# A change to a kernel

A Trainium2 kernel in raw Bass. Each change is traced through the code before it is run; then its result is given, and at the end why.

## The inputs

From the reference program:

~~~python
kernel_name = 'mk_gnn_resnorm_d4_gnn_r32_1c2ccd'
~~~

The reference program's inputs, by name, type and shape:

~~~text
x: float32 [50000, 64]
src: int32 [50000]
dst: int32 [50000]
edge_type_8: int32 [50000]
edge_weight1: float32 [50000, 1]
L1_gnn_W: float32 [8, 64, 64]
L2_gnn_eW1: float32 [129, 128]
L2_gnn_eb1: float32 [128]
L2_gnn_eW2: float32 [128, 128]
L2_gnn_eb2: float32 [128]
L2_gnn_nW1: float32 [192, 128]
L2_gnn_nb1: float32 [128]
L2_gnn_nW2: float32 [128, 64]
L2_gnn_nb2: float32 [64]
L3_gnn_W1: float32 [64, 64]
L3_gnn_b1: float32 [64]
L3_gnn_W2: float32 [64, 64]
L3_gnn_b2: float32 [64]
L3_gnn_W_emb: float32 [64, 64]
L3_gnn_b_emb: float32 [64]
~~~

## The kernel

This version passes the check below. Parts that the changes do not touch are left out, as marked.

~~~python
import itertools
import numpy as np
import concourse.bass as bass
from concourse import mybir
from contextlib import ExitStack
F32 = mybir.dt.float32
F16 = mybir.dt.float16
BF16 = mybir.dt.bfloat16
I32 = mybir.dt.int32
U16 = mybir.dt.uint16
ALU = mybir.AluOpType
ACT = mybir.ActivationFunctionType
# ... lines 13 to 15 left out
D = 64
HID = 128
REL = 8
QUAD = 4
QUADS = 98
ROUNDS = QUADS // 2
QE = QUAD * P
# ... lines 23 to 25 left out
NR = P * T
# ... lines 27 to 37 left out
GS = 16
GROUPS = 49
STEPS = GS * GROUPS
BL = 8
BH = 49
BANKS = 49
RING = 4
SLOTS = 8
UNIT = 28
# ... lines 47 to 50 left out
HELD = 128
BATCHES = T // SLOTS
HS = GS // 2
HOTS = 3
AHEAD = 64
XR = 8
XCHUNKS = 7
KS = STEPS // 7
WHELD = 64
WSLOTS = WHELD // SLOTS
# ... lines 61 to 76 left out
def chunk_of(table, c):
    return table[0:NR, :].rearrange("(p t) f -> p (t f)", p=P)[:, bass.ds(c * CW, CW)]
def prepare(nc, K, src, dst, rel, ew, x, xp):
    with ExitStack() as ctx:
        def sb(name, shape, dt=F32):
            return ctx.enter_context(nc.sbuf_tensor(f"pre_{name}", shape, dt))
        sems = []
        def sem(name):
            sems.append(ctx.enter_context(nc.semaphore(f"pre_{name}")))
            return sems[-1]
        lists = (("src", src, PADKEY), ("dst", dst, PADKEY), ("rel", rel, 0), ("ew", ew, 0))
        raw = [sb(f"raw_{n}", [QUADS, QE], F32 if n == "ew" else I32) for n, _, _ in lists]
        rawf = [sb(f"rawf_{n}", [QUADS, QE]) for n, _, _ in lists[0:3]] + raw[3:4]
        highi = sb("highi", [P, QUAD, QUADS], I32)
        below = sb("below", [P, QUAD, QUADS])
        iotai = sb("iotai", [P, STEPS], I32)
        slotsi = sb("slotsi", [P, QUAD], I32)
        bucketi = sb("bucketi", [P, BL], I32)
# ... lines 95 to 108 left out
        def _(pool):
# ... lines 110 to 122 left out
            nc.gpsimd.iota(iotai[:, :], [[1, STEPS]], base=0, channel_multiplier=0).then_inc(s_const, 1)
# ... lines 124 to 139 left out
        def _(dve):
# ... lines 141 to 159 left out
            nc.vector.tensor_scalar(K["batch"][:, :], iotai[:, 0:BATCHES], float(SLOTS * P), float(SLOTS * P),
                                    ALU.mult, ALU.add)
            nc.vector.tensor_scalar(K["ending"][:, :], iotai[0:1, 0:BATCHES], float(SLOTS), float(SLOTS - 1),
                                    ALU.mult, ALU.add)
            v = 0
            for n, name in enumerate(("src", "dst", "rel", "ew")):
# ... lines 166 to 168 left out
                if n < 2:
                    high, low = K["high_" + name], K["low_" + name]
                    dve.wait_ge(s_v, v)
                    nc.vector.tensor_scalar(highi[:, :, :], K[name][:, :, :], 1.0 / T, 0.5 / T,
                                            ALU.mult, ALU.add).then_inc(s_v, 1)
# ... lines 174 to 176 left out
                    nc.vector.scalar_tensor_tensor(out=low[:, :, :], in0=high[:, :, :],
                                                   scalar=float(-T), in1=K[name][:, :, :],
                                                   op0=ALU.mult, op1=ALU.add).then_inc(s_v, 1)
# ... lines 180 to 185 left out
                    nc.vector.scalar_tensor_tensor(out=low[:, :, :], in0=below[:, :, :],
                                                   scalar=float(T), in1=low[:, :, :],
                                                   op0=ALU.mult, op1=ALU.add).then_inc(s_v, 1)
# ... lines 189 to 207 left out
class Sorter:
    def __init__(self, nc, K, label, order, name, payload, listing):
        self.nc, self.K, self.label, self.order = nc, K, label, order
# ... lines 211 to 213 left out
    def sem(self, name):
        if name not in self.s:
            self.s[name] = self.K["semaphore"](f"order_{name}")
        return self.s[name]
    def forget(self):
        self.s = {}
    def digits(self, sb):
        self.lowi = sb("lowi", [P, T], I32)
        self.bhi = sb("bhi", [P, T], I32)
        self.bli = sb("bli", [P, T], I32)
# ... lines 224 to 226 left out
    def histogram(self, sb, part_h, part_l, work, p_h, p_j, p_s):
# ... lines 228 to 230 left out
        self.prior = sb("prior", [BH, T, BL], I32)
        self.passed = self.prior[:, :, :].rearrange("p t l -> p (t l)").bitcast(BF16).rearrange(
            "p (l k) -> p l k", l=BL)
        self.upper = work[0:BH, :].bitcast(I32).rearrange("p (t l) -> p t l", l=BL)
        self.total = sb("total", [BH, BL])
        self.row = sb("row", [BH, 1])
        self.base = sb("base", [BH, 1])
        self.ends = sb("ends", [BH, BL])
        self.starts = sb("starts", [BH, BL])
        self.endi = sb("endi", [BH, BL], I32)
        self.tilei = sb("tilei", [BH, BL], I32)
        self.lastb = sb("lastb", [BH, BL])
        self.groupi = sb("groupi", [BH, 3], I32)
# ... lines 244 to 246 left out
        self.donei = sb("donei", [1, BATCHES], I32)
        self.clipped = sb("clipped", [1, STEPS], I32)
        self.within = sb("within", [1, STEPS], I32)
        self.steps_i = sb("steps_i", [1, STEPS])
    def placing(self, sb, tile_high, unit_low, p_k, p_ht, p_v):
        self.tile_high, self.unit_low = tile_high, unit_low
        self.p_k, self.p_ht, self.p_v = p_k, p_ht, p_v
        self.place = sb("place", [P, T, 4], I32)
        self.target = sb("target", [P, T], I32)
# ... lines 256 to 261 left out
        self.posi = sb("posi", [P, UNIT], I32)
        self.tile = sb("tile", [P, UNIT], I32)
        self.lane = sb("lane", [P, UNIT], I32)
    def step(self, dve, op):
        self.n += 1
        op.then_inc(self.sem("pre"), 1)
        dve.wait_ge(self.sem("pre"), self.n)
    def dve_digits(self, dve):
# ... lines 270 to 272 left out
        nc.vector.tensor_copy(self.low16[:, :], self.low).then_inc(self.sem("pre"), 1)
        nc.vector.tensor_scalar(self.bhi[:, :], self.lowi[:, :], 3, None, ALU.logical_shift_right
                                ).then_inc(self.sem("pre"), 1)
        self.n += 2
        self.step(dve, nc.vector.tensor_scalar(self.bli[:, :], self.lowi[:, :], BL - 1, None, ALU.bitwise_and))
        nc.vector.tensor_copy(self.bhb[:, :], self.bhi[:, :]).then_inc(self.sem("pre"), 1)
# ... lines 279 to 310 left out
    def dve_prefix(self, dve):
        nc, K = self.nc, self.K
        dve.wait_ge(self.sem("counts"), PARTS)
        self.step(dve, nc.vector.tensor_reduce(self.total[:, :], self.counts.rearrange("p t l -> p l t"),
                                               AX.X, ALU.add))
        nc.vector.tensor_reduce(self.row[:, :], self.total[:, :], AX.X, ALU.add).then_inc(self.sem("row"), 1)
    def pe_base(self, pe):
        pe.wait_ge(self.sem("row"), 1)
        self.nc.tensor.matmul(self.p_s[0:BH, 0:1], self.K["after"][0:BH, 0:BH], self.row[:, :],
                              start=True, stop=True).then_inc(self.sem("base"), 1)
    def dve_starts(self, dve):
        nc, K = self.nc, self.K
        dve.wait_ge(self.sem("base"), 1)
        self.step(dve, nc.vector.tensor_copy(self.base[:, :], self.p_s[0:BH, 0:1]))
        self.step(dve, nc.vector.tensor_tensor_scan(self.ends[:, :], K["ones"][0:BH, 0:BL], self.total[:, :],
                                                    self.base[:, 0:1], ALU.mult, ALU.add))
        self.step(dve, nc.vector.tensor_tensor(self.starts[:, :], self.ends[:, :], self.total[:, :], ALU.subtract))
        nc.vector.tensor_copy(self.prior[:, 0, :], self.starts[:, :]).then_inc(self.sem("pre"), 1)
        self.n += 1
        for l in range(BL):
            nc.vector.tensor_tensor_scan(self.prior[:, 1:T, l], K["ones"][0:BH, 0:T - 1], self.counts[:, 0:T - 1, l],
                                         self.starts[:, l:l + 1], ALU.mult, ALU.add).then_inc(self.sem("pre"), 1)
        self.n += BL
        dve.wait_ge(self.sem("pre"), self.n)
    def dve_split(self, dve):
# ... lines 336 to 338 left out
        self.step(dve, nc.vector.tensor_scalar(self.upper, self.prior[:, :, :], 255, None, ALU.bitwise_and))
        nc.vector.tensor_copy(prior16[:, :, 1, :], self.upper).then_inc(self.sem("prior"), 1)
    def dve_passed(self, dve):
        nc, K = self.nc, self.K
        self.step(dve, nc.vector.tensor_scalar(self.endi[:, :], self.ends[:, :], -1.0, 0.0, ALU.add, ALU.max))
        self.step(dve, nc.vector.tensor_scalar(self.tilei[:, :], self.endi[:, :], 7, None, ALU.logical_shift_right))
        self.step(dve, nc.vector.tensor_tensor(self.lastb[:, :], self.tilei[:, :], K["bucket"][0:BH, :], ALU.add))
        self.step(dve, nc.vector.tensor_copy(self.endi[:, :], self.lastb[:, :]))
        nc.vector.tensor_scalar(self.groupi[:, 0:1], self.endi[:, BL - 1:BL], 4, None, ALU.logical_shift_right
                                ).then_inc(self.sem("pre"), 1)
# ... lines 349 to 351 left out
        nc.vector.tensor_scalar(self.group[:, :], self.groupi[:, :], 1.0, None, ALU.add).then_inc(self.sem("group"), 1)
# ... lines 353 to 364 left out
                             K["ident"][0:BH, 0:BH], start=True, stop=True)
        for l in range(BL):
            mm = nc.tensor.matmul(self.p_steps[0:1, 128:128 + BATCHES], K["ones"][0:BH, 0:1], self.begun[:, l, :],
                                  start=l == 0, stop=l == BL - 1)
        mm.then_inc(self.sem("pgroup"), 1)
        pe.wait_ge(self.sem("passed"), BL)
        for half in range(2):
            for l in range(BL):
                mm = nc.tensor.matmul(self.p_j[half][:, 0:T], K["ones16"][0:BH, 0:P],
                                      self.passed[:, l, half * T:(half + 1) * T], start=l == 0, stop=l == BL - 1)
            mm.then_inc(self.sem("pj"), 1)
    def dve_table(self, dve):
        nc, K, order = self.nc, self.K, self.order
        dve.wait_ge(self.sem("pgroup"), 1)
        nc.vector.tensor_copy(order["banks"][0:1, 0:BANKS], self.p_steps[0:1, 192:192 + BANKS])
        if "halves" in order:
            nc.vector.tensor_copy(order["half_banks"][0:1, :, :], self.p_steps[0:1, 256:384].rearrange(
                "p (k m) -> p m k", k=2)[:, 0:BANKS, :])
        self.step(dve, nc.vector.tensor_scalar(self.done[:, :], self.p_steps[0:1, 128:128 + BATCHES], float(T - 1), None,
                                               ALU.min))
        self.step(dve, nc.vector.tensor_tensor(self.donei[:, :], self.done[:, :], K["ending"][:, :], ALU.add))
        self.step(dve, nc.vector.tensor_scalar(self.donei[:, :], self.donei[:, :], 4, None, ALU.logical_shift_right))
        nc.vector.tensor_scalar(order["used"][0:1, 0:BATCHES], self.donei[:, :], 1.0, None, ALU.add)
        for half in range(2):
            dve.wait_ge(self.sem("pj"), half + 1)
            part = slice(half * T, (half + 1) * T)
            self.step(dve, nc.vector.tensor_copy(order["keys"][:, part], self.p_j[half][:, 0:T]))
        steps_j = order["keys"]
        nc.vector.tensor_scalar(self.clipped[:, :], steps_j[0:1, :], float(T - 1), None, ALU.min
                                ).then_inc(self.sem("pre"), 1)
        self.n += 1
        self.step(dve, nc.vector.tensor_tensor(self.steps_i[:, :], K["iota"][0:1, :], steps_j[0:1, :], ALU.subtract))
        nc.vector.tensor_scalar(self.within[:, :], self.clipped[:, :], 4 * BL - 1, None, ALU.bitwise_and
                                ).then_inc(self.sem("pre"), 1)
        self.n += 1
        if "halves" in order:
            expand = order["expand"][:, :]
            self.step(dve, nc.vector.tensor_copy(expand, self.steps_i[:, :]))
# ... lines 403 to 409 stand in the diff
            half_i = self.steps_i[:, :].rearrange("p (g k) -> p g k", k=HS)
            half_c = self.clipped[:, :].rearrange("p (g k) -> p g k", k=HS)
            nc.vector.tensor_scalar(halves[:, :, 0:1], half_i[:, :, HS - 1:HS], 1.0, None, ALU.add)
            self.step(dve, nc.vector.tensor_scalar(self.clipped[:, :], self.clipped[:, :], 2, None,
                                                   ALU.logical_shift_right))
            nc.vector.tensor_scalar(halves[:, :, 1:2], half_c[:, :, HS - 1:HS], 1.0, None, ALU.add
                                    ).then_inc(self.sem("pre"), 1)
            self.n += 1
            dve.wait_ge(self.sem("pre"), self.n)
        self.step(dve, nc.vector.tensor_scalar(self.clipped[:, :], self.clipped[:, :], 1 if "halves" in order else 3,
                                               None, ALU.logical_shift_right))
        gates = order["gates"][0:1, :, :]
# ... lines 422 to 437 stand in the diff
        nc.vector.tensor_copy(place[:, :, 0], flat(K[other])).then_inc(self.sem("place"), 1)
        nc.vector.scalar_tensor_tensor(out=place[:, :, 1], in0=self.low, scalar=float(P), in1=self.high,
                                       op0=ALU.mult, op1=ALU.add).then_inc(self.sem("place"), 1)
        if third == "rel":
            nc.vector.scalar_tensor_tensor(out=place[:, :, 2], in0=flat(K["src"]), scalar=float(REL),
                                           in1=flat(K["rel"]), op0=ALU.mult, op1=ALU.add
                                           ).then_inc(self.sem("place"), 1)
        else:
            nc.vector.tensor_copy(place[:, :, 2], flat(K[third])).then_inc(self.sem("place"), 1)
        if extra is None:
            nc.vector.memset(place[:, :, 3], 0).then_inc(self.sem("place"), 1)
        else:
            nc.vector.tensor_copy(place.bitcast(F32)[:, :, 3], flat(K[extra])).then_inc(self.sem("place"), 1)
    def dve_rank(self, dve, q):
        h = q % 2
        of = self.p_k[q % len(self.p_k)]
        dve.wait_ge(self.sem("spread"), q + 1)
        if q >= 2:
            dve.wait_ge(self.sem("rank"), q - 1)
        for j in range(QUAD):
            t = q * QUAD + j
            op = self.nc.vector.scalar_tensor_tensor(out=self.scratch[:, h, j, :], in0=of[:, j, :],
                                                     scalar=self.low[:, t:t + 1], in1=self.K["before"][:, :],
                                                     op0=ALU.is_equal, op1=ALU.mult,
                                                     accum_out=self.rank[:, t:t + 1])
        op.then_inc(self.sem("rank"), 1)
    def dve_unit(self, dve, u):
        nc = self.nc
        s_pos = self.sem("pos")
        part = slice(u * UNIT, (u + 1) * UNIT)
        m = 8 * u
        dve.wait_ge(self.sem("rank"), UQ * (u + 1))
        dve.wait_ge(self.sem("found"), UQ * (u + 1))
        nc.vector.tensor_tensor(self.found[:, :, :, :],
                                self.p_v[u % len(self.p_v)][:, 0:UNIT * 2 * BL].rearrange("p (t c l) -> p t c l", c=2, l=BL),
                                bc(self.unit_low(u).unsqueeze(2), [P, UNIT, 2, BL]), ALU.mult).then_inc(s_pos, 1)
        dve.wait_ge(s_pos, m + 1)
        nc.vector.tensor_reduce(self.first[:, :, :], self.found[:, :, :, :], AX.X, ALU.add).then_inc(s_pos, 1)
        dve.wait_ge(s_pos, m + 2)
        nc.vector.scalar_tensor_tensor(out=self.pos[:, :], in0=self.first[:, :, 0], scalar=256.0,
                                       in1=self.rank[:, part], op0=ALU.mult, op1=ALU.add).then_inc(s_pos, 1)
        dve.wait_ge(s_pos, m + 3)
        nc.vector.tensor_tensor(self.posi[:, :], self.pos[:, :], self.first[:, :, 1], ALU.add).then_inc(s_pos, 1)
        dve.wait_ge(s_pos, m + 4)
        nc.vector.tensor_scalar(self.tile[:, :], self.posi[:, :], 7, None, ALU.logical_shift_right).then_inc(s_pos, 1)
        nc.vector.tensor_scalar(self.lane[:, :], self.posi[:, :], P - 1, None, ALU.bitwise_and).then_inc(s_pos, 1)
        dve.wait_ge(s_pos, m + 6)
        nc.vector.scalar_tensor_tensor(out=self.target[:, part], in0=self.lane[:, :], scalar=float(T),
                                       in1=self.tile[:, :], op0=ALU.mult, op1=ALU.add).then_inc(s_pos, 1)
        dve.wait_ge(s_pos, m + 7)
        nc.vector.sem_inc(s_pos, 1)
        nc.vector.sem_inc(self.sem("target"), 1)
# ... lines 490 to 504 left out
    def pe_lookup(self, pe, q):
# ... lines 506 to 510 left out
        for j in range(QUAD):
            t = q * QUAD + j
            at = (t % UNIT) * 2 * BL
            mm = self.nc.tensor.matmul(self.p_v[u % len(self.p_v)][:, at:at + 2 * BL], self.hott[h][:, j, :],
# ... lines 515 to 533 left out
def order_sources(nc, K, sort, x, y):
    with ExitStack() as ctx:
        def sb(name, shape, dt=F32):
            return ctx.enter_context(nc.sbuf_tensor(f"s_{name}", shape, dt))
        def ps(name, shape):
            return ctx.enter_context(nc.psum_tensor(f"s_{name}", shape, F32))
        def sem(name):
            return sort.sem(name)
# ... lines 542 to 578 left out
        before = K["landed"]()
# ... lines 580 to 583 left out
        def half_chunk(table, c):
            return table.rearrange("(p t) f -> p (t f)", p=P)[:, c * HC * D:(c + 1) * HC * D]
# ... lines 586 to 608 left out
        def _(dve):
# ... lines 610 to 660 left out
            nc.vector.tensor_scalar(K["dinv"][:, :], p_deg[1][:, 0:T], 1.0, None, ALU.add).then_inc(s_max, 1)
# ... lines 662 to 665 left out
            nc.vector.tensor_tensor(wemb[:, :], wemb[:, :], K["ident"][:, :], ALU.add)
            nc.vector.memset(K["ones3"][:, :], 1.0)
            b = 0
            def step(op):
                nonlocal b
                op.then_inc(s_bias, 1)
                b += 1
                dve.wait_ge(s_bias, b)
            for parts, to in biases:
                if len(parts) > 1:
                    step(nc.vector.tensor_tensor(parts[0][:, :], parts[0][:, :], parts[1][:, :], ALU.add))
                rest = parts[0]
                for r in range(3):
# ... lines 679 to 683 left out
                    else:
                        step(nc.vector.scalar_tensor_tensor(out=kept[:, :], in0=part16[:, :],
                                                            scalar=K["ident"][0:3, r:r + 1], in1=kept[:, :],
                                                            op0=ALU.mult, op1=ALU.add))
                step(nc.vector.tensor_copy(to[:, :, :], bc(kept[:, :].unsqueeze(1), [3, QUAD, D])))
            rest, to = K["tripled"]
            step(nc.vector.tensor_reduce(which[:, :], K["ident"][0:9, 0:9].rearrange("p (b a) -> p b a", a=3), AX.X,
                                         ALU.add))
            for b3 in range(3):
# ... lines 693 to 697 left out
                else:
                    step(nc.vector.scalar_tensor_tensor(out=rows[:, :], in0=row16[:, :], scalar=which[:, b3:b3 + 1],
                                                        in1=rows[:, :], op0=ALU.mult, op1=ALU.add))
# ... lines 701 to 736 left out
def stair_pass(nc, label, K, order, column, source, sums, fresh=None, sort=None, extra=None, turned=None,
               start=None, scale=None):
    with ExitStack() as ctx:
        def sb(name, shape, dt=F32):
            return ctx.enter_context(nc.sbuf_tensor(f"{label}_{name}", shape, dt))
# ... lines 742 to 744 left out
        def sem(name):
            sems.append(ctx.enter_context(nc.semaphore(f"stair_{name}")))
            return sems[-1]
        msgs = sb("msgs", [P, HELD * D])
        hot = [sb(f"hot{h}", [P, GS, P]) for h in range(2)]
# ... lines 750 to 755 left out
        before = K["landed"]()
# ... lines 757 to 767 left out
        if fresh is not None:
            entry = sb("entry", [P, T, 4], I32)
            code = sb("code", [P, T])
            codet = sb("codet", [PART, QUAD, P])
            tiles_of = sb("tiles_of", [PART, STEPS])
# ... lines 773 to 807 left out
        def _(pool):
            if fresh is not None:
                pool.wait_ge(s_index, 1)
            for i in range(T):
                if i >= HELD and i % SLOTS == 0:
                    pool.wait_ge(s_room, (i - HELD) // SLOTS + 1)
                if i >= SLOTS:
                    pool.wait_ge(s_land[i % SLOTS], before + 16 * (i // SLOTS))
                pool.indirect_dma_start(
                    out=msgs[:, (i % HELD) * D:(i % HELD + 1) * D], out_offset=None, in_=source,
# ... lines 818 to 820 left out
        def _(sp):
# ... lines 822 to 824 left out
            for b in range(BATCHES):
                if HELD // SLOTS <= b + 1 < BATCHES:
                    used = sp.value_load(order["used"][0:1, b + 1 - HELD // SLOTS:b + 2 - HELD // SLOTS],
                                         min_val=1, max_val=GROUPS)
                    sp.wait_ge(s_group, used)
                    sp.sem_inc(s_room, 1)
                for i in range(b * SLOTS, (b + 1) * SLOTS):
                    sp.wait_ge(s_land[i % SLOTS], before + 16 * (i // SLOTS + 1))
                    sp.sem_inc(s_ready, 1)
# ... lines 834 to 839 left out
        def _(dve):
            nc.vector.memset(blank[:, :], 0.0).then_inc(s_blank, 1)
            nc.vector.tensor_copy(nodes[:, 0:P], K["iota"][:, 0:P]).then_inc(s_nodes, 1)
            if fresh is not None:
# ... lines 844 to 854 left out
                for half in range(2):
                    dve.wait_ge(s_pkeys, half + 1)
                    part = slice(half * T, (half + 1) * T)
                    nc.vector.scalar_tensor_tensor(out=order["keys"][:, part], in0=order["keys"][:, part],
                                                   scalar=float(-P), in1=spare[1 + half][:, 0:T],
                                                   op0=ALU.mult, op1=ALU.add).then_inc(s_keys, 1)
                dve.wait_ge(s_keys, 2)
            dve.wait_ge(s_nodes, 1)
            for g in range(GROUPS):
                if g >= 2:
                    dve.wait_ge(s_group, g - 1)
                nc.vector.tensor_tensor(hot[g % 2][:, :, :], bc(nodes[:, 0:P].unsqueeze(1), [P, GS, P]),
                                        bc(order["keys"][:, g * GS:(g + 1) * GS].unsqueeze(2), [P, GS, P]),
                                        ALU.is_equal).then_inc(s_hot, 1)
                tiles = dve.value_load(order["gates"][0:1, g, 0:1], min_val=1, max_val=T)
                banks = dve.value_load(order["gates"][0:1, g, 1:2], min_val=1, max_val=BANKS)
                dve.wait_ge(s_ready, tiles)
                dve.wait_ge(s_free, banks)
                dve.wait_ge(s_hot, g + 1)
                dve.sem_inc(s_go, 1)
# ... lines 875 to 894 left out
                        sort.dve_counts(dve, g // 3 - 2)
                    if g == 26:
                        sort.dve_prefix(dve)
                    if g == 28:
                        sort.dve_starts(dve)
                    if g == 30:
                        sort.dve_split(dve)
                    if g == 32:
                        dve.wait_ge(sort.sem("prior"), 1)
                        sort.dve_passed(dve)
                    if g == 35:
                        sort.dve_table(dve)
        @block.tensor
        def _(pe):
            pe.wait_ge(s_blank, 1)
            for r in range(RING):
                mm = nc.tensor.matmul(ring[:, r * 512:(r + 1) * 512], blank[:, 0:P], blank[:, :], start=True, stop=True)
            if start is not None:
                mm.then_inc(s_begun, 1)
            if fresh is not None:
                pe.wait_ge(s_code, 1)
                for c in range(QUAD):
                    mm = flip128(nc, spare[0][0:PART, c * P:(c + 1) * P], code[:, c * PART:(c + 1) * PART],
                                 K["ident"][:, :])
                mm.then_inc(s_pcode, 1)
                pe.wait_ge(s_codet, 1)
                pe.wait_ge(s_chosen, QUAD)
                for half in range(2):
                    for c in range(QUAD):
                        mm = nc.tensor.matmul(spare[1 + half][:, 0:T], codet[:, c, :],
                                              chosen[:, c, half * T:(half + 1) * T], start=c == 0, stop=c == QUAD - 1)
                    mm.then_inc(s_pkeys, 1)
            if extra is not None:
                pe.wait_ge(s_list, 16)
                for c in range(QUAD):
                    mm = flip128(nc, spare[0][0:PART, c * P:(c + 1) * P],
                                 entry.bitcast(F32)[:, c * PART:(c + 1) * PART, 3], K["ident"][:, :])
# ... lines 932 to 947 stand in the diff
                                          skip_group_check=True)
                mm.then_inc(s_group, 1)
                if turned is not None and g == 1:
                    for half, (a, b) in enumerate(((0, 4), (4, 7))):
                        for k in range(a, b):
                            mm = flip128(nc, spare[1 + half][0:KS, (k - a) * P:(k - a + 1) * P],
                                         order["keys"][:, k * KS:(k + 1) * KS], K["ident"][:, :])
                        mm.then_inc(s_pkeyt, 1)
                if sort is not None:
                    if 4 <= g < 4 + 3 * PARTS and g % 3 == 1:
                        sort.pe_counts(pe, g // 3 - 1)
                    if g == 26:
                        sort.pe_base(pe)
                    if g == 33:
                        sort.pe_steps(pe)
        @block.scalar
        def _(act):
            if fresh is not None:
                act.wait_ge(s_pcode, 1)
                nc.scalar.copy(codet[:, :, :], spare[0][0:PART, :].rearrange("p (c e) -> p c e", c=QUAD)
                               ).then_inc(s_codet, 1)
            def load_first(b):
                act.dma_start(first[b % RING][:, :], begin[:, b * 512:(b + 1) * 512]).then_inc(s_first[b % RING], 16)
            def begin_bank(b):
                act.wait_ge(s_first[b % RING], 16 * (b // RING + 1))
                nc.scalar.copy(ring[:, b % RING * 512:(b % RING + 1) * 512], first[b % RING][:, :]).then_inc(s_free, 1)
            def bank_out(m):
                r = m % RING
                if scale is None:
                    nc.scalar.copy(stage[r][:, :], ring[:, r * 512:(r + 1) * 512]).then_inc(s_stage, BL)
                    return
                for k in range(BL):
                    at = r * 512 + k * D
                    nc.scalar.activation(stage[r][:, k * D:(k + 1) * D], ring[:, at:at + D], ACT.Identity,
                                         scale=scale[:, m * BL + k:m * BL + k + 1]).then_inc(s_stage, 1)
            if start is None:
                act.wait_ge(s_blank, 1)
                act.sem_inc(s_free, RING)
# ... lines 986 to 1002 left out
            for m in range(BANKS):
                r = m % RING
                done = act.value_load(order["banks"][0:1, m:m + 1], min_val=1, max_val=GROUPS)
# ... lines 1006 to 1027 left out
def mlp_pass(nc, K, order, source, expanded, keyrows, ews, messages, sums, weights):
    with ExitStack() as ctx:
        def sb(name, shape, dt=F32):
            return ctx.enter_context(nc.sbuf_tensor(f"m_{name}", shape, dt))
# ... lines 1032 to 1034 left out
        def sem(name):
            sems.append(ctx.enter_context(nc.semaphore(f"mlp_{name}")))
            return sems[-1]
        region = sb("region", [P, T * D])
        pairs = region[:, 0:XR * 1024]
        msgs = region[:, XR * 1024:XR * 1024 + WHELD * HID]
        far = sb("far", [P, AHEAD * D])
        keyrow = [sb(f"keyrow{r}", [P, GS * P], F16) for r in range(HOTS)]
        hot = [sb(f"hot{r}", [P, GS, P]) for r in range(HOTS)]
        later = XR * 1024 + WHELD * HID
# ... lines 1045 to 1051 left out
        table = region.bitcast(I32)[0:1, later + 12 * QE:later + 12 * QE + STEPS]
# ... lines 1053 to 1060 left out
        before = K["landed"]()
# ... lines 1062 to 1073 left out
        s_step = sem("step")
# ... lines 1075 to 1085 left out
        s_table = sem("table")
# ... lines 1087 to 1102 left out
        def _(pool):
# ... lines 1104 to 1112 left out
            for b in range(BATCHES):
                pool.wait_ge(s_back[b % WSLOTS], 16 * (b // WSLOTS + 1))
                pool.sem_inc(s_ready, SLOTS)
        @block.sync
        def _(sp):
# ... lines 1118 to 1120 left out
            def hand_rows(c):
                sp.wait_ge(s_near[c % RING], 16 * (c // RING + 1))
                sp.sem_inc(s_held, XCHUNKS)
            def load_keys(g):
                if g >= HOTS:
                    sp.wait_ge(s_turned, g - HOTS + 1)
                sp.dma_start(keyrow[g % HOTS][:, :],
                             keyrows[g * GS:(g + 1) * GS, :].rearrange("s e -> (s e)").partition_broadcast(P)
# ... lines 1129 to 1145 left out
            for g in range(XCHUNKS + 3, GROUPS):
# ... lines 1147 to 1152 left out
            def load_pair(c):
# ... lines 1154 to 1157 left out
                sp.dma_start(pairs[:, r * 1024:(r + 1) * 1024].rearrange("p (t f) -> p t f", f=2 * D),
# ... lines 1159 to 1181 left out
                    load_weights(q + 3)
                if q >= 1:
                    keep(q - 1)
            keep(QUADS - 1)
            for h in range(2):
                sp.wait_ge(s_kept[h], 16 * (QUADS // 2))
            for b in range(BATCHES):
                r = b % WSLOTS
                if b >= WSLOTS:
                    used = sp.value_load(order["used"][0:1, b - WSLOTS:b - WSLOTS + 1], min_val=1, max_val=GROUPS)
                    sp.wait_ge(s_half, used * 2)
                sp.dma_start(msgs[:, r * batch:(r + 1) * batch], kept[:, b * batch:(b + 1) * batch]
                             ).then_inc(s_back[r], 16)
        @block.vector
        def _(dve):
            nc.vector.memset(blank[:, :], 0.0).then_inc(s_blank, 1)
            nc.vector.tensor_copy(nodes[:, 0:P], K["iota"][:, 0:P]).then_inc(s_nodes, 1)
            def turned(g):
                dve.wait_ge(s_keyrow[g % HOTS], 16 * (g // HOTS + 1))
                if g >= HOTS:
                    dve.wait_ge(s_step, g - HOTS + 1)
                nc.vector.tensor_scalar(hot[g % HOTS][:, :, :].rearrange("p k e -> p (k e)"), keyrow[g % HOTS][:, :],
                                        K["slots"][:, 0:1], None, ALU.is_equal).then_inc(s_turned, 1)
            turned(0)
            for g in range(GROUPS):
                if g + 1 < GROUPS:
                    turned(g + 1)
                tiles = dve.value_load(order["gates"][0:1, g, 0:1], min_val=1, max_val=T)
                banks = dve.value_load(order["gates"][0:1, g, 1:2], min_val=1, max_val=BANKS)
                dve.wait_ge(s_room, tiles)
                dve.wait_ge(s_held, banks)
                dve.wait_ge(s_turned, g + 1)
                dve.sem_inc(s_start, 1)
            for q in range(QUADS):
                dve.wait_ge(s_p2, q + 1)
                if q >= 2:
                    dve.wait_ge(s_e2, q - 1)
# ... lines 1219 to 1225 stand in the diff
            def one_hots(g):
                if g >= HOTS:
                    dve.wait_ge(s_half, 2 * (g - HOTS) + 2)
                nc.vector.tensor_tensor(hot[g % HOTS][:, :, :], bc(nodes[:, 0:P].unsqueeze(1), [P, GS, P]),
                                        bc(order["keys"][:, g * GS:(g + 1) * GS].unsqueeze(2), [P, GS, P]),
                                        ALU.is_equal).then_inc(s_hot, 1)
            one_hots(0)
            for g in range(GROUPS):
                if g + 1 < GROUPS:
                    one_hots(g + 1)
                for e in (2 * g, 2 * g + 1):
                    tiles = dve.value_load(order["halves"][0:1, e, 0:1], min_val=1, max_val=T)
                    banks = dve.value_load(order["halves"][0:1, e, 1:2], min_val=1, max_val=QUADS)
                    dve.wait_ge(s_ready, tiles)
                    dve.wait_ge(s_free, banks)
                    if e == 2 * g:
                        dve.wait_ge(s_hot, g + 1)
                    dve.sem_inc(s_go, 1)
        @block.tensor
        def _(pe):
            pe.wait_ge(s_blank, 1)
            for r in range(RING):
                nc.tensor.matmul(ring[:, r * 512:(r + 1) * 512], blank[:, 0:P], blank[:, :], start=True, stop=True)
            for g in range(GROUPS):
                _, at = nc.values_load_multi_w_load_instructions(
                    order["expand"][0:1, g * GS:(g + 1) * GS], [mybir.EngineType.PE], min_val=0,
                    max_val=((T - 1) * D << 16) + (RING * BL - 1) * D,
                    skip_runtime_bounds_check_because="the bucket is below T and the tile is masked to the ring")
                pe.wait_ge(s_start, g + 1)
                for k in range(GS):
                    tile = nc.s_assert_within(
                        at[k] & 0xffff, 0, (RING * BL - 1) * D,
                        skip_runtime_bounds_check_because="the tile is masked to the ring before it is stored")
                    bucket = nc.s_assert_within(
                        at[k] >> 16, 0, (T - 1) * D,
                        skip_runtime_bounds_check_because="the bucket is clipped to T - 1 before it is stored")
                    mm = nc.tensor.matmul(ring[:, bass.ds(tile, D)], hot[g % HOTS][:, k, :],
# ... lines 1263 to 1265 left out
            def turn(q):
# ... lines 1267 to 1269 left out
                at = q % (2 * XR) * QUAD * P
                for j in range(QUAD):
                    mm = flip128(nc, p_t[:, j * P:(j + 1) * P], pairs[:, at + j * P:at + (j + 1) * P], K["ident"][:, :])
# ... lines 1273 to 1297 left out
            for g in range(GROUPS):
                _, at = nc.values_load_multi_w_load_instructions(
                    table[:, g * GS:(g + 1) * GS], [mybir.EngineType.PE], min_val=0,
                    max_val=((RING * QUAD - 1) * HID << 16) + (WHELD - 1) * HID,
                    skip_runtime_bounds_check_because="both parts are masked to their rings before they are stored")
                pe.wait_ge(s_go, 2 * g + 1)
                for k in range(GS):
# ... lines 1305 to 1307 left out
                    tile = nc.s_assert_within(
                        at[k] & 0xffff, 0, (WHELD - 1) * HID,
                        skip_runtime_bounds_check_because="the tile is masked to the ring before it is stored")
                    bucket = nc.s_assert_within(
                        at[k] >> 16, 0, (RING * QUAD - 1) * HID,
# ... lines 1313 to 1318 left out
        def _(act):
            act.wait_ge(s_blank, 1)
            act.sem_inc(s_room, RING * BL)
            for b in range(BATCHES):
                r = b % RING
                done = act.value_load(order["used"][0:1, b:b + 1], min_val=1, max_val=GROUPS)
# ... lines 1325 to 1357 left out
            act.sem_inc(s_free, RING)
            for m in range(QUADS):
                r = m % RING
                done = act.value_load(order["half_banks"][0:1, m // 2, m % 2:m % 2 + 1], min_val=1, max_val=2 * GROUPS)
# ... lines 1362 to 1372 left out
def place_and_relate(nc, K, sort, x, agg, x1, xw, wall):
    with ExitStack() as ctx:
        def sb(name, shape, dt=F32):
            return ctx.enter_context(nc.sbuf_tensor(f"d_{name}", shape, dt))
# ... lines 1377 to 1379 left out
        def sem(name):
            sems.append(ctx.enter_context(nc.semaphore(f"relate_{name}")))
            return sems[-1]
# ... lines 1383 to 1423 left out
        before = K["landed"]()
# ... lines 1425 to 1475 left out
        def _(dve):
# ... lines 1477 to 1481 left out
            def norm(c, n):
# ... lines 1483 to 1490 left out
                if n == 1:
                    dve.wait_ge(s_v, c + 1)
                    nc.vector.tensor_tensor(value[:, :, :], value[:, :, :], got_x[h][:, :, :], ALU.add
                                            ).then_inc(s_value, 1)
                if n == 2:
                    dve.wait_ge(s_value, c + 1)
                    nc.vector.tensor_reduce(mean[:, :], value[:, :, :], AX.X, ALU.add).then_inc(s_w, 1)
# ... lines 1498 to 1505 left out
                if n == 5:
                    dve.wait_ge(s_sq, c + 1)
                    nc.vector.tensor_reduce(var[:, :], sq[:, :, :], AX.X, ALU.add).then_inc(s_var, 1)
# ... lines 1509 to 1610 left out
def node_pass(nc, label, K, kind, ins, outs, weights=None, copy=None, turned=None):
# ... lines 1612 to 1616 left out
    with ExitStack() as ctx:
        def sb(name, shape, dt=F32):
            return ctx.enter_context(nc.sbuf_tensor(f"{label}_{name}", shape, dt))
# ... lines 1620 to 1622 left out
        def sem(name):
            sems.append(ctx.enter_context(nc.semaphore(f"node_{name}")))
            return sems[-1]
# ... lines 1626 to 1682 left out
        def _(sp):
# ... lines 1684 to 1689 left out
            def store(c, h):
                sp.wait_ge(s_done, c + 1)
                for n, table in enumerate(outs):
                    of = result[n][h][:, :, :].rearrange("p t f -> p (t f)")
                    if kind != "conv2":
                        sp.dma_start(chunk_of(table, c), of).then_inc(s_out[h], 16)
                        continue
                    full, tail = table
# ... lines 1698 to 1747 left out
        def _(dve):
            def scale_of(name, c):
                return bc(K[name][:, bass.ds(c * CH, CH)].unsqueeze(2), [P, CH, D])
            def means(c, h):
                nc.vector.tensor_reduce(mean[h][:, :], value[h][:, :, :], AX.X, ALU.add).then_inc(s_w, 1)
# ... lines 1753 to 1760 left out
            def variance(c):
                dve.wait_ge(s_sq, c + 1)
                nc.vector.tensor_reduce(var[:, :], sq[:, :, :], AX.X, ALU.add).then_inc(s_var, 1)
# ... lines 1764 to 1776 left out
            def out_of(i, k, first):
# ... lines 1778 to 1784 left out
                nc.vector.tensor_tensor(value[h][:, part, :], p_o[b][:, 0:QUAD, :], got[0][h][:, part, :],
                                        ALU.add).then_inc(s_o, 1)
# ... lines 1787 to 1839 left out
        def _(pool):
            if not normed:
                return
            def body(i, first, last):
                for h in range(2):
                    c = i * 2 + h
                    if kind == "mlp":
                        pool.wait_ge(s_c, c + 1)
                        pool.sem_inc(s_turn, 1)
# ... lines 1849 to 1860 left out
                    pool.sem_inc(s_turn, 1)
# ... lines 1862 to 1939 left out
        def _(pe):
            if not dense:
                def turn(i, first, last):
                    for k in range(NS):
# ... lines 1944 to 1948 left out
                        pe.sem_inc(s_turn, 1)
# ... lines 1950 to 1956 left out
            def flip(i, k, first):
# ... lines 1958 to 1964 left out
                pe.sem_inc(s_turn, 1)
# ... lines 1966 to 2024 left out
def gnn(nc, x, src, dst, rel, ew, W, eW1, eb1, eW2, eb2, nW1, nb1, nW2, nb2, W1, b1, W2, b2, We, be, out):
    def table(name, rows=NR, width=D):
        return nc.dram_tensor(name, [rows, width], F32, kind="Internal").ap()
    xp = table("x_padded")
    y0 = table("y0")
    x1 = table("x1")
    x2 = table("x2")
    x2t = table("x2_turned")
    x3 = table("x3")
    y3 = table("y3")
    y4 = table("y4")
    tail = table("out_tail", T)
    xw = table("x_by_relation", NR * REL)
    listing = {n: nc.dram_tensor(f"list_{n}", [NR, 4], I32, kind="Internal").ap() for n in ("S", "D")}
    agg0 = table("agg0")
    agg1 = table("agg1")
    sums2 = table("sums2", NR, HID)
    messages = table("messages", NR, HID)
    ews = nc.dram_tensor("ew_by_source", [T, 9, P], BF16, kind="Internal").ap()
    keyrows = nc.dram_tensor("keys_by_step", [STEPS, P], F16, kind="Internal").ap()
    x2s = table("pairs_by_edge", NR, 2 * D)
    agg3 = table("agg3")
    agg4 = table("agg4")
    with ExitStack() as ctx:
        def sb(name, shape, dt=F32):
            return ctx.enter_context(nc.sbuf_tensor(name, shape, dt))
        K = {name: sb(name, shape) for name, shape in (
            ("ident", [P, P]), ("before", [P, P]), ("after", [P, P]), ("iota", [P, STEPS]), ("slots", [P, QUAD]),
            ("bucket", [P, BL]), ("ones", [P, T]), ("eps", [P, 1]),
            ("dis", [P, T]), ("dinv", [P, T]), ("zero", [88, 2 * D]))}
        semaphores = {}
        def semaphore(name):
            if name not in semaphores:
                semaphores[name] = ctx.enter_context(nc.semaphore(name))
            return semaphores[name]
        K["semaphore"] = semaphore
        K["slots_dma"] = [semaphore(f"slot{r}") for r in range(SLOTS)]
        passes = itertools.count()
        K["landed"] = lambda: 16 * (T // SLOTS) * next(passes)
        K["iota16"] = sb("iota16", [P, T], F16)
        K["iotab"] = sb("iotab", [P, BH], BF16)
        K["ident16"] = sb("ident16", [P, P], F16)
        K["identb"] = sb("identb", [P, P], BF16)
        K["ones16"] = sb("ones16", [P, P], BF16)
        K["batch"] = sb("batch", [P, BATCHES])
# ... lines 2070 to 2076 stand in the diff
        orders["S"]["expand"] = sb("expand", [1, STEPS], I32)
        wall = sb("wall", [P, REL * D])
        we1 = sb("we1", [P, HID])
        we1d = sb("we1d", [9, HID])
        we1d16 = sb("we1d16", [9, HID], BF16)
        we2 = sb("we2", [P, HID])
        be1 = sb("be1", [P, 1])
        be2 = sb("be2", [P, HID])
        wnx = sb("wnx", [P, 2, HID])
        wna = sb("wna", [HID, HID])
        wn2 = sb("wn2", [HID, D])
        bn1 = sb("bn1", [P, 1])
        w1 = sb("w1", [P, P])
        w2 = sb("w2", [P, P])
        wemb = sb("wemb", [P, P])
        bias = {name: sb(f"bias_{name}", [3, D]) for name in ("n2", "1", "2", "emb")}
        bias16 = {name: sb(f"bias16_{name}", [3, QUAD, D], BF16) for name in ("n2", "1", "2")}
        K["ones3"] = sb("ones3", [3, P], BF16)
        K["diagonal"] = (w1[:, :], w2[:, :], wemb[:, :], wnx[:, :, :])
        K["residual"] = wemb
        K["tripled"] = (we1d, we1d16)
        K["biases"] = (((bias["n2"],), bias16["n2"]), ((bias["1"],), bias16["1"]),
                       ((bias["2"], bias["emb"]), bias16["2"]))
        def column(a):
            return a.rearrange("(n a) -> n a", a=1)
        loads = ((wall[0:D, :].rearrange("i (r h) -> i r h", r=REL), W.rearrange("r i h -> i r h")),
                 (wall[D:P, :].rearrange("i (r h) -> i r h", r=REL), W.rearrange("r i h -> i r h")), (we1[:, :], eW1[0:2 * D, :]),
                 (we1d[:, :], eW1[2 * D:2 * D + 1, :].rearrange("a h -> (a h)").partition_broadcast(9)), (we2[:, :], eW2), (be1[:, :], column(eb1)),
                 (be2[:, :], eb2.partition_broadcast(P)), (wnx[0:D, 0, :], nW1[0:D, :]), (wnx[D:P, 1, :], nW1[0:D, :]),
                 (wna[:, :], nW1[D:D + HID, :]), (wn2[:, :], nW2), (bn1[:, :], column(nb1)),
                 (w1[0:D, 0:D], W1), (w1[D:P, D:P], W1), (w2[0:D, 0:D], W2), (w2[D:P, D:P], W2),
                 (wemb[0:D, 0:D], We), (wemb[D:P, D:P], We),
                 (bias["n2"][:, :], nb2.partition_broadcast(3)), (bias["1"][:, :], b1.partition_broadcast(3)),
                 (bias["2"][:, :], b2.partition_broadcast(3)), (bias["emb"][:, :], be.partition_broadcast(3)))
        K["loads"] = loads
        sorting = ctx.enter_context(ExitStack())
        def sorted_by(name, shape, dt=F32):
            return sorting.enter_context(nc.sbuf_tensor(name, shape, dt))
# ... lines 2115 to 2117 left out
        for order in orders.values():
# ... lines 2119 to 2156 left out
~~~

## The check

Each version is built for the chip and then run in the instruction-level simulator with its race detector on. The run must end, and the outputs must be finite and agree with the reference within bounds. A version can fail by a data race, a semaphore race, a deadlock, NaN or inf, wrong values, a read of memory that it has not written, or a refusal by the build. The simulator fills memory that was never written with NaN and refuses most reads of bytes that still belong to an earlier tile. The race detector takes semaphore waits and drains, with what follows from them, as order. Queue order serves between TensorE's matmuls and transposes, except in the row-tile case below; on another engine it does not order a compute instruction's write after an earlier compute instruction's read, whatever the distance. It also counts as data races, when nothing orders them, two engines on one PSUM bank and 32-partition quadrant, reads included; two matmuls from different row tiles of one tiling mode into one bank and quadrant; and two Pool instructions in which different Q7 cores both read or both write the same 16 partitions, the cores being counted from each operand's start partition. A wait on an engine's compute instruction covers its earlier compute instructions. Most reads of SBUF or PSUM bytes last written under another tensor's name are refused, padding included.

## Change 1, to the kernel above

~~~diff
--- before.py
+++ after.py
@@ -403,7 +403,7 @@
             self.step(dve, nc.vector.tensor_scalar(expand, expand, RING * BL - 1, None, ALU.bitwise_and))
             nc.vector.tensor_scalar(expand, expand, 6, None, ALU.logical_shift_left).then_inc(self.sem("pre"), 1)
             self.n += 1
-            buckets = order["table"][:, :]
+            buckets = order["pairs"][0:1, :, :].rearrange("p s c -> p (s c)").bitcast(I32)
             self.step(dve, nc.vector.tensor_scalar(buckets, self.clipped[:, :], 22, None, ALU.logical_shift_left))
             self.step(dve, nc.vector.tensor_tensor(expand, expand, buckets, ALU.bitwise_or))
             halves = order["halves"][0:1, :, :]
@@ -422,16 +422,17 @@
         rows_i = self.steps_i[:, :].rearrange("p (g k) -> p g k", k=GS)
         rows_c = self.clipped[:, :].rearrange("p (g k) -> p g k", k=GS)
         nc.vector.tensor_scalar(gates[:, :, 0:1], rows_i[:, :, GS - 1:GS], 1.0, None, ALU.add)
-        nc.vector.tensor_scalar(gates[:, :, 1:2], rows_c[:, :, GS - 1:GS], 1.0, None, ALU.add)
-        self.step(dve, nc.vector.tensor_copy(order["table"][:, :], self.steps_i[:, :]))
-        self.step(dve, nc.vector.tensor_scalar(order["table"][:, :], order["table"][:, :], HELD - 1, None,
-                                               ALU.bitwise_and))
-        self.step(dve, nc.vector.tensor_scalar(order["table"][:, :], order["table"][:, :], 6, None,
+        self.step(dve, nc.vector.tensor_scalar(gates[:, :, 1:2], rows_c[:, :, GS - 1:GS], 1.0, None, ALU.add))
+        pairs, tile = order["pairs"][:, :, :], self.clipped
+        self.step(dve, nc.vector.tensor_copy(tile[:, :], self.steps_i[:, :]))
+        self.step(dve, nc.vector.tensor_scalar(tile[:, :], tile[:, :], HELD - 1, None, ALU.bitwise_and))
+        self.step(dve, nc.vector.tensor_scalar(tile[:, :], tile[:, :], 6, None, ALU.logical_shift_left))
+        nc.vector.tensor_copy(pairs[:, :, 0], tile[:, :]).then_inc(self.sem("pre"), 1)
+        self.n += 1
+        self.step(dve, nc.vector.tensor_scalar(self.within[:, :], self.within[:, :], 6, None,
                                                ALU.logical_shift_left))
-        self.step(dve, nc.vector.tensor_scalar(self.within[:, :], self.within[:, :], 22, None,
-                                               ALU.logical_shift_left))
-        nc.vector.tensor_tensor(order["table"][:, :], self.within[:, :], order["table"][:, :], ALU.bitwise_or
-                                ).then_inc(self.sem("steps"), 1)
+        self.step(dve, nc.vector.tensor_copy(pairs[:, :, 1], self.within[:, :]))
+        nc.vector.sem_inc(self.sem("steps"), 1)
     def dve_payload(self, dve):
         nc, K, place = self.nc, self.K, self.place
         other, third, extra = self.payload
@@ -932,16 +933,16 @@
                 mm.then_inc(s_pextra, 1)
             for g in range(GROUPS):
                 _, at = nc.values_load_multi_w_load_instructions(
-                    order["table"][0:1, g * GS:(g + 1) * GS], [mybir.EngineType.PE], min_val=0,
-                    max_val=((RING * BL - 1) * D << 16) + (HELD - 1) * D,
+                    order["pairs"][0:1, g * GS:(g + 1) * GS, :].rearrange("p s c -> p (s c)"), [mybir.EngineType.PE],
+                    min_val=0, max_val=(HELD - 1) * D,
                     skip_runtime_bounds_check_because="both parts are masked to their rings before they are stored")
                 pe.wait_ge(s_go, g + 1)
                 for k in range(GS):
                     tile = nc.s_assert_within(
-                        at[k] & 0xffff, 0, (HELD - 1) * D,
+                        at[2 * k], 0, (HELD - 1) * D,
                         skip_runtime_bounds_check_because="the tile is masked to the ring before it is stored")
                     bucket = nc.s_assert_within(
-                        at[k] >> 16, 0, (RING * BL - 1) * D,
+                        at[2 * k + 1], 0, (RING * BL - 1) * D,
                         skip_runtime_bounds_check_because="the bucket is masked to the ring before it is stored")
                     mm = nc.tensor.matmul(ring[:, bass.ds(bucket, D)], hot[g % 2][:, k, :],
                                           msgs[:, bass.ds(tile, D)], start=False, stop=False,
@@ -1219,7 +1220,8 @@
                 nc.vector.tensor_tensor(biased[q % 2].rearrange("p (t f) -> p t f", f=HID), p_2[:, :, :],
                                         bc(weights["b2"][:, :].unsqueeze(1), [P, QUAD, HID]), ALU.add
                                         ).then_inc(s_b2, 1)
-            nc.vector.tensor_scalar(table, order["table"][:, :], (WHELD - 1) << 6 | (RING * QUAD - 1) << 22, None,
+            packed = order["pairs"][0:1, :, :].rearrange("p s c -> p (s c)").bitcast(I32)
+            nc.vector.tensor_scalar(table, packed, (WHELD - 1) << 6 | (RING * QUAD - 1) << 22, None,
                                     ALU.bitwise_and).then_inc(s_table, 1)
             dve.wait_ge(s_table, 1)
             nc.vector.tensor_scalar(table, table, 1, None, ALU.logical_shift_left).then_inc(s_table, 1)
@@ -2070,7 +2072,7 @@
         K["ending"] = sb("ending", [1, BATCHES])
         orders = {n: {"index": {c: sb(f"index_{n}{c}", [P, T], I32) for c in columns},
                       "used": sb(f"used_{n}", [1, 64], U16), "keys": sb(f"keys_{n}", [P, STEPS]),
-                      "table": sb(f"table_{n}", [1, STEPS], I32), "gates": sb(f"gates_{n}", [1, GROUPS, 2], U16), "banks": sb(f"banks_{n}", [1, 64], U16)}
+                      "pairs": sb(f"pairs_{n}", [1, STEPS, 2], U16), "gates": sb(f"gates_{n}", [1, GROUPS, 2], U16), "banks": sb(f"banks_{n}", [1, 64], U16)}
                   for n, columns in (("S", (0, 2)), ("D", (0, 2)))}
         orders["S"]["halves"] = sb("halves", [1, 2 * GROUPS, 2], U16)
         orders["S"]["half_banks"] = sb("half_banks", [1, BANKS, 2], U16)
~~~

### Trace

1. Hunks in order.
 - Hunk 1, `dve_table`, "halves" branch: the scratch `buckets` moves from `order["table"]` to `order["pairs"]` viewed as 784 I32 words.
 - Hunk 2, tail of `dve_table`: the second gates write becomes a `step`. The tile part is built in `self.clipped`, and tile and bucket are copied as U16 into `pairs[:, :, 0]` and `pairs[:, :, 1]`. `within` is shifted by 6 instead of 22, and "steps" is raised by a queue `sem_inc`.
 - Hunk 3, PE loop of `stair_pass`: 32 U16 values are loaded per group instead of 16 I32 words, and the `& 0xffff` and `>> 16` go.
 - Hunk 4, `mlp_pass`: the packed words come from a bitcast of `pairs`.
 - Hunk 5: `table_S`/`table_D` [1, 784] I32 become `pairs_S`/`pairs_D` [1, 784, 2] U16.

2. Space and names. The old tensor has 784 * 4 = 3136 bytes on a partition; the new one has 784 * 2 * 2 = 3136. Nothing grows. The printed uses of `order["table"]` are the scratch, the tail of `dve_table`, the PE load and the mlp mask, and all four are rewritten. The `table` in `mlp_pass` is its own view of `region`. Whether an omitted line still names `order["table"]` cannot be seen.

3. Scratch use in hunk 1. `pairs[0:1].rearrange("p s c -> p (s c)")` is 1568 contiguous U16 elements; the bitcast to I32 gives 784, the shape of `self.clipped`. The tensor starts as its own allocation, so alignment to 4 bytes is expected rather than printed. The write of `buckets` is a `step`, so DVE waits for it; the OR into `expand` reads it and is itself a `step`. Could the later U16 writes overwrite `buckets` before the OR has read it? The wait after the OR stands between them, so that read is finished. The name of the bytes is `pairs_S` throughout.

4. The tail of `dve_table`, reuse of `clipped`. `rows_c` is a view of `self.clipped`, and `tile` is the same buffer. Is the copy `tile <- steps_i` a write after an unordered read by the gates instruction? Before the change that gates write carried no increment. Now it is `self.step(dve, nc.vector.tensor_scalar(gates[:, :, 1:2], ...))`, which increments "pre" and waits for the new `self.n` before the copy issues. That added wait is exactly what the reuse needs. The gates write of column 0 is earlier on the same engine and is covered by the same wait.

5. Earlier readers of `clipped`. `within` was taken from `clipped` with an increment and `self.n += 1`; its count is included in the wait after the final shift of `clipped`. In the S order, `halves[:, :, 1:2]` also increments, followed by an explicit `dve.wait_ge(self.sem("pre"), self.n)`. In the D order, the shift of `clipped` by 3 follows the `within` read without a wait between; those lines are untouched by the diff and belong to the version stated to pass. The new overwrite of `clipped` comes after waits that cover both.

6. Counts of "pre" in the new tail, starting at n = N after the shift of `clipped`. The gates step takes N+1 and waits; copy to tile N+2 and waits; AND N+3 and waits; shift by 6 N+4 and waits. Then `tensor_copy(pairs[:, :, 0])` increments to N+5 with `self.n += 1` and no wait. The step on `within` is N+6 and waits for 6 more than N, so the pairs copy is covered too. The copy to `pairs[:, :, 1]` is N+7 and waits. Every increment has its count and all come from DVE, so no wait can be met by another instruction's increment.

7. Neighbours without a wait: `pairs[:, :, 0] <- tile` and `within <<= 6`. They touch `pairs` and `clipped` on one side, `within` on the other, so no bytes are shared. `within <<= 6` in place reads and writes the same elements, as the older shift by 22 did, and its last writer was waited on long before.

8. Publication through "steps". Before, the increment hung on the final OR. Now `nc.vector.sem_inc(self.sem("steps"), 1)` is a sequencer operation, and the PSUM page of the Trainium skill warns that such an increment is no completion signal by itself. Does it fire early? The last `step` waits for N+7, which the copy of the bucket raises at its completion; the queue cannot pass that wait, so `pairs`, `gates` and `used` are all complete. The total raised is still 1. No printed line waits on "steps".

9. Values. `clipped` as tile holds `steps_i & 127`, then times 64: first step 0 gives 0, a middle tile 65 gives 4160, the largest 127 gives 8128. `within & 31` times 64 gives at most 1984. Both fit U16, and the I32 to U16 copy converts integers far below 2^24. The bitwise operations run on I32 buffers (`clipped`, `within`). The outputs are U16 with a step of 2 elements in SBUF; element alignment of 2 bytes holds.

10. Packing for `mlp_pass`. The low half-word of a word is column 0, tile << 6; the high one is column 1, bucket << 6, that is bucket << 22 in the word. For tile 65 and bucket 17: 4160 | 17 << 22, the same word the old OR made. The mask `(WHELD - 1) << 6 | (RING * QUAD - 1) << 22` leaves tile 1 and bucket 1; the shift left by one makes steps of 128 = HID. The result agrees with the old `table`. The tensor is `pairs_S` in both writing and reading, so no foreign name arises.

11. PE load. `order["pairs"][0:1, g*16:(g+1)*16, :]` flattens to 32 elements; g = 0 covers elements 0..31, g = 24 768..799, g = 48 1536..1567, the last being the end of the tensor. `at[2*k]` is the tile with bound 8128, and `at[2*k + 1]` the bucket with bound 1984; k = 15 uses 30 and 31. `msgs[:, ds(8128, 64)]` ends at 8192 = HELD * D. `ring[:, ds(1984, 64)]` ends at 2048 = RING * 512. Both hold.

12. Is a U16 register load legal, and do 32 values fit? `order["gates"]` and `order["used"]` are U16 and read by `value_load`, which shows 2-byte loads work there. For the multi-load, neither the element type rule nor the register limit is printed; the old form needed 16 loaded words plus two derived values per step, the new needs 32 direct ones. This remains the open point.

13. Ordering of the PE loads against DVE writes: D's table is made during the S pass (`sort.dve_table` at g == 35) and writes `pairs_D`, while PE reads `pairs_S`. No overlap there.

14. Weighing. No lost wait, wrong value or unowned byte appears. The riskiest new access is the overwrite of `clipped` after `rows_c` is read, closed by the gates write having become a `step`. The remaining risk is a build refusal over 32 registers or a U16 multi-load. The forecast is a pass.

Verdict before the run: it passes the check (chance of passing: 82 in 100).

### Result

The version passed the check. It also gave the right result on a Trainium2 chip.

## Why change 1 passed

A near version was refused by the build:

~~~text
AssertionError: ran out of SBUF while allocating tensor e0_steps_i (dt.float32[1, 784]); need 3136B, have 2304B (base=227040, top=229344)
  line 2130, in gnn: stair_pass(nc, "e0", K, orders["S"], 0, y0, agg0, fresh=listing["S"], sort=sorts["D"], extra=ews, turned=keyrows)
  line 807, in stair_pass: sort.histogram(sb, [sb(f"part_h{r}", [P, PARTT, BH], BF16)[:, :, :] for r in range(2)],
  line 250, in histogram: self.steps_i = sb("steps_i", [1, STEPS])
  line 747, in sb: return ctx.enter_context(nc.sbuf_tensor(f"{label}_{name}", shape, dt))
~~~

From that version to this one:

~~~diff
--- before.py
+++ after.py
@@ -404,5 +404,5 @@
             nc.vector.tensor_scalar(expand, expand, 6, None, ALU.logical_shift_left).then_inc(self.sem("pre"), 1)
             self.n += 1
-            buckets = order["table"][:, :]
+            buckets = order["pairs"][0:1, :, :].rearrange("p s c -> p (s c)").bitcast(I32)
             self.step(dve, nc.vector.tensor_scalar(buckets, self.clipped[:, :], 22, None, ALU.logical_shift_left))
             self.step(dve, nc.vector.tensor_tensor(expand, expand, buckets, ALU.bitwise_or))
@@ -423,20 +423,15 @@
         rows_c = self.clipped[:, :].rearrange("p (g k) -> p g k", k=GS)
         nc.vector.tensor_scalar(gates[:, :, 0:1], rows_i[:, :, GS - 1:GS], 1.0, None, ALU.add)
-        nc.vector.tensor_scalar(gates[:, :, 1:2], rows_c[:, :, GS - 1:GS], 1.0, None, ALU.add)
-        self.step(dve, nc.vector.tensor_copy(order["table"][:, :], self.steps_i[:, :]))
-        self.step(dve, nc.vector.tensor_scalar(order["table"][:, :], order["table"][:, :], HELD - 1, None,
-                                               ALU.bitwise_and))
-        self.step(dve, nc.vector.tensor_scalar(order["table"][:, :], order["table"][:, :], 6, None,
-                                               ALU.logical_shift_left))
-        pairs = order["pairs"][:, :, :]
-        nc.vector.tensor_copy(pairs[:, :, 0], order["table"][:, :]).then_inc(self.sem("pre"), 1)
+        self.step(dve, nc.vector.tensor_scalar(gates[:, :, 1:2], rows_c[:, :, GS - 1:GS], 1.0, None, ALU.add))
+        pairs, tile = order["pairs"][:, :, :], self.clipped
+        self.step(dve, nc.vector.tensor_copy(tile[:, :], self.steps_i[:, :]))
+        self.step(dve, nc.vector.tensor_scalar(tile[:, :], tile[:, :], HELD - 1, None, ALU.bitwise_and))
+        self.step(dve, nc.vector.tensor_scalar(tile[:, :], tile[:, :], 6, None, ALU.logical_shift_left))
+        nc.vector.tensor_copy(pairs[:, :, 0], tile[:, :]).then_inc(self.sem("pre"), 1)
         self.n += 1
         self.step(dve, nc.vector.tensor_scalar(self.within[:, :], self.within[:, :], 6, None,
                                                ALU.logical_shift_left))
         self.step(dve, nc.vector.tensor_copy(pairs[:, :, 1], self.within[:, :]))
-        self.step(dve, nc.vector.tensor_scalar(self.within[:, :], self.within[:, :], 16, None,
-                                               ALU.logical_shift_left))
-        nc.vector.tensor_tensor(order["table"][:, :], self.within[:, :], order["table"][:, :], ALU.bitwise_or
-                                ).then_inc(self.sem("steps"), 1)
+        nc.vector.sem_inc(self.sem("steps"), 1)
     def dve_payload(self, dve):
         nc, K, place = self.nc, self.K, self.place
@@ -1226,5 +1221,6 @@
                                         bc(weights["b2"][:, :].unsqueeze(1), [P, QUAD, HID]), ALU.add
                                         ).then_inc(s_b2, 1)
-            nc.vector.tensor_scalar(table, order["table"][:, :], (WHELD - 1) << 6 | (RING * QUAD - 1) << 22, None,
+            packed = order["pairs"][0:1, :, :].rearrange("p s c -> p (s c)").bitcast(I32)
+            nc.vector.tensor_scalar(table, packed, (WHELD - 1) << 6 | (RING * QUAD - 1) << 22, None,
                                     ALU.bitwise_and).then_inc(s_table, 1)
             dve.wait_ge(s_table, 1)
@@ -2077,5 +2073,5 @@
         orders = {n: {"index": {c: sb(f"index_{n}{c}", [P, T], I32) for c in columns},
                       "used": sb(f"used_{n}", [1, 64], U16), "keys": sb(f"keys_{n}", [P, STEPS]),
-                      "table": sb(f"table_{n}", [1, STEPS], I32), "pairs": sb(f"pairs_{n}", [1, STEPS, 2], U16), "gates": sb(f"gates_{n}", [1, GROUPS, 2], U16), "banks": sb(f"banks_{n}", [1, 64], U16)}
+                      "pairs": sb(f"pairs_{n}", [1, STEPS, 2], U16), "gates": sb(f"gates_{n}", [1, GROUPS, 2], U16), "banks": sb(f"banks_{n}", [1, 64], U16)}
                   for n, columns in (("S", (0, 2)), ("D", (0, 2)))}
         orders["S"]["halves"] = sb("halves", [1, 2 * GROUPS, 2], U16)
~~~

The tightest place is SBUF. `pairs` is [1, 784, 2] U16, 784 * 2 * 2 = 3136 bytes, and it replaces `table`, 784 * 4 = 3136 bytes, in both orders, so the total equals that of the passing kernel.

The near version kept `table` beside `pairs`: 2 * 3136 = 6272 bytes more. Its message says `steps_i` needs 3136B and has 2304B, 832 short. With both `table` tensors gone, 2304 + 6272 = 8576 bytes would stand there. The rule comes from the message and code: a reservation must fit between base and top.

Dropping `table` makes three of its roles move, each kept sound by printed lines. The scratch for `buckets` and the mlp's `packed` are I32 views of `pairs`; `packed` reads it with tile << 6 in the low half and bucket << 6 in the high half, which is the old word. The tile is built in `self.clipped`, which the gates line still reads through `rows_c`; that line became a `self.step`, so the overwrite waits for the read. The Trainium skill's Vector engine page says the drain does not replace a semaphore for a read after a write. `nc.vector.sem_inc(self.sem("steps"), 1)` follows a step that has already waited. A run without the gates step: not run.

The trace in hindsight. The forecast was right. Step 2 decided the near version's point: 3136 bytes out, 3136 in. Step 4 closed the riskiest new access, the overwrite of `clipped`.

Recomputed: the bounds 8128 and 1984, the word for tile 65 and bucket 17, the slices up to 1567 and the seven increments all hold. 

The result settles step 12: a U16 multi-load of 32 values is accepted. It also settles step 2's doubt about an unseen use of `order["table"]` that runs. Step 13 assumed the S/D pairing from left-out calls; the near version's message prints `orders["S"]` with `sort=sorts["D"]`. Step 8 found no printed line that waits on "steps", and step 5 left the D order's shift to the passing version.

To carry over. When a change repacks a table in a kernel whose SBUF is nearly full, count whether the new tensor replaces the old one or stands beside it, per copy. Then follow every scratch role of the removed tensor to its new buffer and check that the last reader there is waited on.
